# A change to a kernel

A Trainium2 kernel in raw Bass. Each change is traced through the code before it is run; then its result is given, and at the end why.

## The inputs

From the reference program:

~~~python
kernel_name = 'mk_gnn_resnorm_d4_gnn_r64_5759e9'
~~~

The reference program's inputs, by name, type and shape:

~~~text
x: float32 [100000, 32]
src: int32 [25000]
dst: int32 [25000]
edge_attr3_2x32: float32 [25000, 2, 32]
edge_attr_3: float32 [25000, 3]
edge_attr_32: float32 [25000, 32]
edge_weight: float32 [25000]
L0_gnn_w1: float32 [1, 64]
L0_gnn_b1: float32 [64]
L0_gnn_w2: float32 [64, 384]
L0_gnn_b2: float32 [384]
L2_gnn_W1: float32 [96, 64]
L2_gnn_b1: float32 [64]
L2_gnn_W2: float32 [64, 32]
L2_gnn_b2: float32 [32]
L3_gnn_W1: float32 [32, 32]
L3_gnn_b1: float32 [32]
L3_gnn_W2s: float32 [32, 64]
L3_gnn_b2s: float32 [64]
L3_gnn_W2d: float32 [32, 64]
L3_gnn_b2d: float32 [64]
L3_gnn_attn: float32 [1, 2, 32]
~~~

## The kernel

This version passes the check below. Parts that the changes do not touch are left out, as marked.

~~~python
from contextlib import ExitStack
from functools import partial
from math import pi, sqrt
import concourse.bass as bass
from concourse import mybir
N_NODES, FEAT = 100000, 32
N_EDGES = 25000
P = 128
T = -(-N_EDGES // P)
E_PAD = P * T
FULL = N_EDGES // T
EVEN = FULL // 16 * 16
# ... lines 13 to 15 left out
HI = -(-(N_NODES >> LOG_LO) // 16) * 16
# ... lines 17 to 26 left out
ENDS = 8
# ... lines 28 to 33 left out
SLOTS = 2
# ... lines 35 to 43 left out
EARLY = CHUNKS - 1
# ... lines 45 to 50 left out
D_ROWS = 60
D_CHUNKS = N_NODES // (P * D_ROWS)
D_TAIL = N_NODES - D_CHUNKS * P * D_ROWS
TAIL_P, TAIL_ROWS = D_TAIL // 4, 4
NODE_STEPS = 3
N_WEIGHT_LOADS = 20
UNIT_ROWS = 12
D_UNITS = D_ROWS // UNIT_ROWS
PLAIN = 2
X_SLOTS, XP_SLOTS = 2, 3
DST_FIRST = 1
COPIES_FIRST = (4, 2)
PAIRS_PER_COPY = 2
EW_SLOTS = 3
# ... lines 65 to 70 stand in the diff
    ALU, ACT, AX = mybir.AluOpType, mybir.ActivationFunctionType, mybir.AxisListType.X
    with ExitStack() as ctx:
        def sb(name, shape, dt=f32):
            return ctx.enter_context(nc.sbuf_tensor(name, shape, dt))
        def sem(name):
            return ctx.enter_context(nc.semaphore(name))
        def dram(name, shape, dt=f32):
            return nc.dram_tensor(name, shape, dt).ap()
        pos_table = dram("pos_table", (HI * P, 1))
# ... lines 80 to 89 left out
        def edge_rows(words, width):
            return words[:, 0:T * width].rearrange("p (t f) -> p t f", f=width)
# ... lines 92 to 100 left out
        def carver(of):
            at = [0]
            def carve(parts, *dims, dt=f32):
# ... lines 104 to 107 left out
                view = of[0:parts, at[0]:at[0] + words]
# ... lines 109 to 160 left out
        end_col = sb("end_col", [P, 32])
# ... lines 162 to 167 left out
        gw2 = sb("gw2", [HF + 1, 2 * HF])
        gtmp = sb("gtmp", [HF + 1, HF])
        attn_rep = sb("attn_rep", [P, HF])
        gw1 = sb("gw1", [P, P])
        gw3 = sb("gw3", [HF + 1, FEAT])
        gb1 = sb("gb1", [P, FEAT])
        gb1c = sb("gb1c", [P, FEAT])
        nodes_w = sb("nodes_w", [P, 2 * P])
        nodes_t = sb("nodes_t", [P, P])
# ... lines 177 to 182 stand in the diff
        src_rows = [sem(f"src_rows_{c}") for c in range(CHUNKS)]
        dst_rows = [sem(f"dst_rows_{c}") for c in range(CHUNKS)]
        pos_rows = sem("pos_rows")
        x_loaded, x_stored = [sem(f"x_loaded_{k}") for k in range(X_SLOTS)], [sem(f"x_stored_{k}") for k in range(XP_SLOTS)]
        node_pos_in, x_copied = sem("node_pos_in"), sem("x_copied")
        var_ready, std_ready = sem("var_ready"), sem("std_ready")
        centered, squared = sem("centered"), sem("squared")
        ends_ready, ends_turned = sem("ends_ready"), sem("ends_turned")
        carry_ready, carry_turned = sem("carry_ready"), sem("carry_turned")
# ... lines 192 to 203 left out
        zeros_stored, count_ready, count_turned = sem("zeros_stored"), sem("count_ready"), sem("count_turned")
        short_ready = sem("short_ready")
        few_done, more_done, rest_done = sem("few_done"), sem("more_done"), sem("rest_done")
        hop_done, hop_more, hop_rest = sem("hop_done"), sem("hop_more"), sem("hop_rest")
        first_hop_ready, first_hop_out = sem("first_hop_ready"), sem("first_hop_out")
        sums2_in = [sem(f"sums2_in_{c}") for c in range(CHUNKS)]
        short_in = sem("short_in")
        acc_ready = sem("acc_ready")
        sums_in = [sem(f"sums_in_{c}") for c in range(CHUNKS)]
        n_loaded = [sem(f"n_loaded_{s}") for s in range(SLOTS)]
        n_turned, n_xt, n_mm = sem("n_turned"), sem("n_xt"), sem("n_mm")
        n_bank = sem("n_bank")
        n_var, n_std, n_z, n_zsq, n_out = sem("n_var"), sem("n_std"), sem("n_z"), sem("n_zsq"), sem("n_out")
        n_stored = [sem(f"n_stored_{s}") for s in range(SLOTS)]
        ea_in = sem("ea_in")
        e_cat, e_turned, e_catT = sem("e_cat"), sem("e_turned"), sem("e_catT")
        e_h, e_hT, e_v, e_vused = sem("e_h"), sem("e_hT"), sem("e_v"), sem("e_vused")
        a_cat, a_turned, a_catT, a_mm = sem("a_cat"), sem("a_turned"), sem("a_catT"), sem("a_mm")
        a_act, a_used = sem("a_act"), sem("a_used")
        quad_rows = [[sem(f"quad_rows_{k}_{s}") for s in range(SLOTS)] for k in (3, 4)]
        rf_in = [sem(f"rf_in_{s}") for s in range(SLOTS)]
        exp_req, exp_done = sem("exp_req"), sem("exp_done")
        res_mm, res_used = sem("res_mm"), sem("res_used")
# ... lines 227 to 250 left out
        x_in = cv(P, X_SLOTS, D_ROWS, FEAT)
        cv = carver(A_sum[:].rearrange("p t f -> p (t f)"))
        x_out = cv(P, XP_SLOTS, D_ROWS, FEAT + 1)
        cv = carver(work_flat)
        n_x = cv(P, SLOTS, D_ROWS, FEAT)
        n_o = cv(P, SLOTS, D_ROWS, FEAT)
        n_q = cv(P, SLOTS, D_ROWS, FEAT)
        n_s = cv(P, SLOTS * 4, D_ROWS)
        n_xT = small2[:].rearrange("p a t -> p (a t)")[:, 0:SLOTS * 3 * P].rearrange("p (s w) -> p s w", s=SLOTS)
        cv = carver(A_sum[:].rearrange("p t f -> p (t f)"))
        keys, top, top_i = cv(P, 3, T), cv(P, 3, TOP), cv(P, 3, TOP, dt=i32)
        kept, run, before, run_end, spare = cv(P, T), cv(P, T), cv(P, T), cv(P, T), cv(P, TOP)
# ... lines 263 to 270 left out
        unit = cv(P, T, 5)
# ... lines 272 to 307 left out
        def bcast(ap, n):
            return ap.unsqueeze(len(ap.shape)).to_broadcast(list(ap.shape) + [n])
# ... lines 310 to 313 left out
        def pipeline(eng, *steps, after={}, loop=False, head=0):
            lag = len(steps) - 1
            def turn(i, parity):
                for k, step in enumerate(steps):
                    if step is None or isinstance(i, int) and not 0 <= i - k < QUADS:
                        continue
                    step(i - k, (parity - k) % SLOTS)
            i = 0
            while i < QUADS + lag:
                end = min([t for t in after if t >= i] + [QUADS - 1]) + 1
                pairs = (end - i) // 2
                if loop and i > lag + head and i % 2 == 0 and pairs > 1:
                    with eng.Fori(i // 2, i // 2 + pairs) as pair:
                        turn(pair * 2, 0)
                        turn(pair * 2 + 1, 1)
                    i += 2 * pairs
                else:
                    turn(i, i % 2)
# ... lines 332 to 338 left out
        def quad_of(turn):
            if isinstance(turn, int) and turn < END_QUADS:
                return QUADS - END_QUADS + turn
            return turn - END_QUADS
# ... lines 343 to 348 left out
        HOOKS = dict(soft_max=12, exp_scores=13, weights=13, exp_rows=14, normalise=15, turn=16, take_turned=17, product=18,
                     take_product=19, sums=20, add=21, square=22, variance=23, root=24, scale=25)
        def in_time(hooks):
            after, late = {}, []
            last = QUADS + SLOTS - 1
            timed = [(CHUNK_QUADS * c + HOOKS[name], partial(part, c)) for name, part, chunks in hooks for c in chunks]
# ... lines 355 to 360 left out
        def in_turn(*steps):
            for i in range(CHUNKS + len(steps) - 1):
                for k, step in enumerate(steps):
# ... lines 364 to 370 left out
        NODE_PAIRS = [(0, 3, False), (3, 4, False), (4, 5, False), (5, D_CHUNKS // 2, True)]
        assert D_CHUNKS % 2 == 1 and D_UNITS % 2 == 1
        def node_chunks(eng, body, first, last, tail):
            if first == 0:
                body(0, 0, 0, P, D_ROWS)
                body(1, 0, 1, P, D_ROWS)
                first = 1
            if last > first:
                with eng.Fori(first, last) as i:
                    body(i * 2, i, 0, P, D_ROWS)
                    body(i * 2 + 1, i, 1, P, D_ROWS)
            if tail:
                body(D_CHUNKS - 1, D_CHUNKS // 2, 0, P, D_ROWS)
                body(D_CHUNKS, D_CHUNKS // 2, 1, TAIL_P, TAIL_ROWS)
        def node_rows(ap, c, parts):
            if parts == P:
                return ap[bass.ds(c * (P * D_ROWS), P * D_ROWS), :].rearrange("(p r) f -> p r f", p=P)
            return ap[D_CHUNKS * P * D_ROWS:N_NODES, :].rearrange("(p r) f -> p r f", p=parts)
        def node_units(slot, n_rows):
            if n_rows == TAIL_ROWS:
                return [(0, slot, TAIL_ROWS)]
            return [(j, (slot + j) % SLOTS, UNIT_ROWS) for j in range(D_UNITS)]
        block = ctx.enter_context(nc.Block())
        @block.sync
        def _(sp):
# ... lines 396 to 433 left out
            def x_parts(c):
                return (P, D_ROWS) if c < D_CHUNKS else (TAIL_P, TAIL_ROWS)
            def load_x(c):
                parts, n_rows = x_parts(c)
                if c >= X_SLOTS:
                    sp.wait_ge(x_copied, c - X_SLOTS + 1)
                sp.dma_start(x_in[0:parts, c % X_SLOTS, 0:n_rows, :], node_rows(x, c, parts)).then_inc(x_loaded[c % X_SLOTS], 16)
            def store_x(c):
                parts, n_rows = x_parts(c)
                sp.wait_ge(x_copied, c + 1)
                sp.dma_start(node_rows(x_pos, c, parts), x_out[0:parts, c % XP_SLOTS, 0:n_rows, :]
# ... lines 445 to 454 left out
            full_rows = D_CHUNKS * P * D_ROWS
            sp.dma_start(node_pos[:, 0:D_CHUNKS * D_ROWS].rearrange("p (c r) -> p c r", r=D_ROWS),
                         pos_table[0:full_rows, :].rearrange("(c p r) a -> p c (r a)", p=P, r=D_ROWS)).then_inc(node_pos_in, 16)
            sp.dma_start(node_pos[0:TAIL_P, D_CHUNKS * D_ROWS:D_CHUNKS * D_ROWS + TAIL_ROWS],
                         pos_table[full_rows:N_NODES, :].rearrange("(p r) a -> p (r a)", r=TAIL_ROWS)).then_inc(node_pos_in, 16)
            for c in range(D_CHUNKS + 1):
                store_x(c)
                if c + X_SLOTS <= D_CHUNKS:
                    load_x(c + X_SLOTS)
            def exchange(k, of, order=range(CHUNKS)):
                for i, c in enumerate(order):
                    sp.wait_ge(table_ready, parts_until(k) - CHUNKS + i + 1)
                    sp.dma_start(chunk(tables[k].rearrange(main3, t=T), c), chunk(of, c)).then_inc(table_stored, 16)
            def load_nodes(c, half, slot, parts, n_rows):
                sp.wait_ge(n_turned, c * D_UNITS + D_UNITS)
                sp.dma_start(n_x[0:parts, slot, 0:n_rows, :], node_rows(x, c, parts)).then_inc(n_loaded[slot], 16)
# ... lines 471 to 473 left out
            node_chunks(sp, load_nodes, 0, 1, False)
            exchange(0, tmp_wide)
            ahead = [1] + [last + 1 for _, last, _ in NODE_PAIRS[:2]] + [D_CHUNKS // 2]
            node_chunks(sp, load_nodes, ahead[0], ahead[1], False)
# ... lines 478 to 483 left out
            node_chunks(sp, load_nodes, ahead[1], ahead[2], False)
# ... lines 485 to 489 left out
            node_chunks(sp, load_nodes, ahead[2], ahead[3], True)
# ... lines 491 to 526 left out
        def _(pool):
# ... lines 528 to 593 left out
            for k in range(XP_SLOTS):
                pool.wait_ge(x_stored[k], 16 * len(range(k, D_CHUNKS + 1, XP_SLOTS)))
# ... lines 596 to 659 left out
            for k in (3, 4):
                pool.wait_ge(table_stored, 16 * parts_until(k))
                pool.wait_ge(gather_ok, k + 2)
                for q in range(QUADS):
# ... lines 664 to 672 left out
                    first = 4 * (quad_of(q) if k == 3 else q)
                    gather(lambda t: A_src[:, t, :], tables[k], pos_i, edge_limit, lambda t: here,
                           range(first, first + 4))
            for slot in range(SLOTS):
                pool.wait_ge(n_stored[slot], 16 * (D_CHUNKS // 2 + 1))
            for i, c in enumerate(LAST_ORDER):
# ... lines 679 to 685 left out
        def _(act):
# ... lines 687 to 692 left out
            def norm_steps(of, squares=A_sum, order=range(CHUNKS), scale=1.0 / FEAT, bias=eps_t):
                base = done["norm"] * CHUNKS
                done["norm"] += 1
                def square(i):
                    act.wait_ge(f_centered, base + i + 1)
                    nc.scalar.activation(chunk(squares, order[i]), chunk(of, order[i]), ACT.Square).then_inc(f_squared, 1)
# ... lines 699 to 705 left out
            def next_square(of):
                done["square"] += 1
                act.wait_ge(centered, done["square"])
                nc.scalar.activation(A_sum[:], of[:], ACT.Square).then_inc(squared, 1)
# ... lines 710 to 721 left out
            def copy_x(c):
                parts, n_rows = (P, D_ROWS) if c < D_CHUNKS else (TAIL_P, TAIL_ROWS)
                to = x_out[0:parts, c % XP_SLOTS, 0:n_rows, :]
# ... lines 725 to 730 left out
                nc.scalar.copy(to[:, :, FEAT], node_pos[0:parts, c * D_ROWS:c * D_ROWS + n_rows])
                nc.scalar.copy(to[:, :, 0:FEAT], x_in[0:parts, c % X_SLOTS, 0:n_rows, :]).then_inc(x_copied, 1)
            act.wait_ge(ew_turned, 1)
            nc.scalar.copy(ew_rows[:, 0, :], banks[0][:, 0:P])
            nc.scalar.copy(ew_rows[0:T - P, 1, :], banks[1][0:T - P, 0:P]).then_inc(ew_copied, 1)
# ... lines 736 to 745 left out
            copies = list(range(D_CHUNKS + 1))
# ... lines 747 to 759 left out
                nc.scalar.activation(hidT[:, slot, :], ew_all[:, q % EW_SLOTS, slot * 2 * P:(slot + 1) * 2 * P], ACT.Relu,
                                     bias=b1col[:], scale=w1col[:]).then_inc(hid_ready, 1)
                if slot == 1 and q + EW_SLOTS < QUADS:
                    act.wait_ge(hid_ready, u + 1 + SLOTS)
                    load_ew(q + EW_SLOTS)
                if copies and u % PAIRS_PER_COPY == 1:
                    copy_x(copies.pop(0))
            norm(A_dst, ONE_VAR / FEAT, one_eps)
            act.wait_ge(gather_ok, 2)
# ... lines 769 to 775 stand in the diff
                slot, parts, u = unit_sizes(c, j)
# ... lines 777 to 793 stand in the diff
                var, dev = n_s[0:parts, 4 * slot, 0:n_rows], n_s[0:parts, 4 * slot + 1, 0:n_rows]
                def node_root(k, scale, eps):
                    act.wait_ge(n_var, c * 2 + k)
                    nc.scalar.activation(dev, var, ACT.Sqrt, scale=scale, bias=eps[0:parts]).then_inc(n_std, 1)
                def node_square(half):
                    rows = slice(half * (n_rows // 2), (half + 1) * (n_rows // 2))
                    act.wait_ge(n_z, 2 * c + half + 1)
                    nc.scalar.activation(n_q[0:parts, slot, rows, :], n_o[0:parts, slot, rows, :],
                                         ACT.Square).then_inc(n_zsq, 1)
                def node_store():
                    node_root(2, 1.0 / FEAT, eps_t)
                    act.wait_ge(n_out, c + 1)
                    act.dma_start(node_rows(out, c, parts), n_o[0:parts, slot, 0:n_rows, :]).then_inc(n_stored[slot], 16)
                return [lambda: node_root(1, THREE_VAR / FEAT, three_eps), lambda: node_square(0), lambda: node_square(1),
                        node_store]
            def nodes(first, last_pair, tail):
                chunks = list(range(2 * first, 2 * last_pair)) + ([D_CHUNKS - 1, D_CHUNKS] if tail else [])
# ... lines 811 to 825 stand in the diff
            next_root(1.0)
            for window in NODE_PAIRS[1:]:
                nodes(*window)
            next_square(A_src)
            next_root(TWO_VAR / FEAT, two_eps)
            next_root(THREE_VAR / FEAT, three_eps)
            norm(A_dst)
            for slot in range(SLOTS):
                act.wait_ge(n_stored[slot], 16 * (D_CHUNKS // 2 + 1))
            act.sem_inc(e_catT, SLOTS)
            act.sem_inc(e_hT, SLOTS)
            def copy_turned(q, slot):
                act.wait_ge(e_turned, q + (1 + SLOTS))
                act.wait_ge(e_h, q + 1)
                nc.scalar.copy(catT[:, slot, :], banks[slot][0:96, :]).then_inc(e_catT, 1)
# ... lines 841 to 862 left out
            def copy_turned3(q, slot):
                act.wait_ge(a_turned, q + (1 + SLOTS))
                act.wait_ge(a_mm, q + 1)
                nc.scalar.copy(catT3[:, slot, :], banks[slot][0:HF + 1, :]).then_inc(a_catT, 1)
            def slope(q, slot):
# ... lines 868 to 872 left out
                nc.scalar.copy(A_dst[:, bass.ds(q * 4, 4), :], banks[4 + slot][:, 0:P].rearrange("p (t f) -> p t f", f=FEAT)
# ... lines 874 to 889 left out
            def take_turned(width, n):
                act.wait_ge(msg_turned, n)
                if width > 512:
                    nc.scalar.copy(msgT[:, 512:width], banks[7][:, 0:width - 512])
                width = min(width, 512)
                nc.scalar.copy(msgT[:, 0:width], banks[6][:, 0:width]).then_inc(msg_T, 1)
            def take_product(columns, n):
                act.wait_ge(msg_mm, n)
                to = A_msg[:, columns, :].rearrange("p t f -> p (t f)")
                width = min(to.shape[1], 512)
                if to.shape[1] > 512:
                    nc.scalar.copy(to[:, 512:], banks[7][:, 0:to.shape[1] - 512])
                nc.scalar.copy(to[:, 0:width], banks[6][:, 0:width]).then_inc(msg_out, 1)
            def take_sums(c):
# ... lines 904 to 910 left out
                nc.scalar.copy(run_same[:, :, 1:], mid(same[:, columns_of(c)], FEAT))
                nc.scalar.copy(sums_rows[:, 16:], banks[7][:, 0:MSG - 512].rearrange("p (t f) -> p t f", f=FEAT))
                nc.scalar.copy(sums_rows[:, 0:16], banks[6][:].rearrange("p (t f) -> p t f", f=FEAT)).then_inc(msg_out, 1)
            def columns_of(c):
                return slice(c * GATHER_CHUNK, (c + 1) * GATHER_CHUNK)
            first, early = slice(0, ENDS), range(EARLY)
# ... lines 917 to 935 left out
            with act.Else():
# ... lines 937 to 950 left out
                take_product(first, EARLY + 2)
# ... lines 952 to 957 left out
        def _(pe):
            def turn(out_ap, in_ap, n):
                return nc.tensor.transpose(out_ap, in_ap, ident[0:n, 0:n])
            seams = {"n": 0}
            def seam(width):
                seams["n"] += 1
                pe.wait_ge(ends_ready, 3 + seams["n"])
                turn(banks[6][0:width, 0:P], end_col[:, 0:width], P).then_inc(ends_turned, 1)
                pe.wait_ge(carry_ready, seams["n"])
                turn(banks[7][:, 0:width], seam_shift[0:width, :], width).then_inc(carry_turned, 1)
            pe.wait_ge(consts_ready, 1)
            half = HI // 2
            pe.wait_ge(digits_ready, 1)
            for h in range(2):
                nc.tensor.matmul(banks[6 + h][:, 0:half], zero_hot[:], iota16[:, 0:half], start=True, stop=False)
            pe.sem_inc(onehots_used, HIST_SLOTS)
            for i in range(T // GATHER_CHUNK):
                for k in range(HIST_UNITS):
# ... lines 976 to 978 left out
                    for j in range(2):
                        for h in range(2):
                            last = nc.tensor.matmul(banks[6 + h][:, 0:half], lo_hot[:, 2 * slot + j, :],
                                                    hi_hot[:, 2 * slot + j, h * half:(h + 1) * half],
                                                    start=False, stop=False)
                    last.then_inc(onehots_used, 1)
            for h in range(2):
                last = nc.tensor.matmul(banks[6 + h][:, 0:half], zero_hot[:], iota16[:, 0:half], start=False, stop=True)
            last.then_inc(counted, 1)
            pe.wait_ge(loaded_edges, 96)
            turn(banks[0][:, 0:P], ew[:, 0:P], P)
            turn(banks[1][0:T - P, 0:P], ew[:, P:T], P).then_inc(ew_turned, 1)
            pe.wait_ge(count_copied, 1)
            for h in range(2):
                of = node_count[:, h * half:(h + 1) * half]
                nc.tensor.matmul(banks[2 + h][:, 0:half], upto, of, start=True, stop=True)
                last = nc.tensor.matmul(banks[4 + h][:, 0:half], all_ones, of, start=True, stop=True)
            last.then_inc(summed, 1)
            pe.wait_ge(pos_f_ready, 1)
            for k in range(7):
                n = min(P, HI - k * P)
                last = turn(banks[4 + k // 4][0:n, (k % 4) * P:(k % 4 + 1) * P], pos_f[:, k * P:k * P + n], P)
# ... lines 1001 to 1005 left out
            turn(banks[6][0:1, 0:P], end_col[:, 0:1], P).then_inc(ends_turned, 1)
# ... lines 1007 to 1020 left out
                                                w2fold[:], start=True, stop=True)
                    last.then_inc(radial_ready, 1)
            for i in range(SHORT_AFTER * GATHER_CHUNK // 4):
                radial_pair(i)
            pe.wait_ge(count_ready, 1)
            turn(banks[6][0:1, P:2 * P], most_edges[:], P)
            turn(banks[6][0:1, 0:P], spare[:, 0:1], P).then_inc(count_turned, 1)
            for i in range(SHORT_AFTER * GATHER_CHUNK // 4, QUADS):
                radial_pair(i)
# ... lines 1030 to 1060 stand in the diff
                    pe.wait_ge(count_ready, 2)
                    turn(banks[6][0:1, 0:P], end_col[:, 0:1], P).then_inc(count_turned, 1)
            seam(32)
            pe.sem_inc(e_turned, SLOTS)
            pe.sem_inc(e_h, SLOTS)
            pe.sem_inc(e_v, SLOTS)
            def turn_cat(q, slot):
                pe.wait_ge(e_cat, q + 1)
                pe.wait_ge(e_catT, q + 1)
                for j in range(4):
                    last = turn(banks[slot][0:96, j * P:(j + 1) * P], cat[:, slot, j, :], P)
# ... lines 1072 to 1090 left out
            def turn_cat3(q, slot):
                pe.wait_ge(a_cat, q + 1)
                pe.wait_ge(a_catT, q + 1)
                for j in range(4):
                    last = turn(banks[slot][0:HF + 1, j * P:(j + 1) * P], cat3[:, slot, j, :], P)
# ... lines 1096 to 1109 left out
            def turn_messages(first_column, n_quads, n):
# ... lines 1111 to 1113 left out
                for k in range(n_quads):
                    t = first_column + 4 * k
                    last = turn(banks[6 + k // 4][:, k % 4 * P:(k % 4 + 1) * P],
# ... lines 1117 to 1125 left out
            after, late = in_time([("turn", lambda c: turn_messages(c * GATHER_CHUNK, CHUNK_QUADS, c + 1), early),
# ... lines 1127 to 1142 left out
        def _(v):
            ends_reg = []
            count = {"norm": 0, "seq": 0, "root": 0, "square": 0, "ends": 0, "turned": 0, "carry": 0}
            def step(ins):
                count["seq"] += 1
                ins.then_inc(dve_seq, 1)
                v.wait_ge(dve_seq, count["seq"])
# ... lines 1150 to 1160 left out
            def total(o, a, op=ALU.add):
                return v.tensor_reduce(out=o, in_=a, axis=AX, op=op)
# ... lines 1163 to 1167 left out
            def norm_steps(a, make, finish, squares=A_sum, order=range(CHUNKS), centered=False):
                base = count["norm"] * CHUNKS
                count["norm"] += 1
                def center(i):
# ... lines 1172 to 1176 left out
                    step(total(chunk(stat, c), chunk(a, c)))
                    step(ts(chunk(stat, c), chunk(stat, c), -1.0 / FEAT, ALU.mult))
                    tt(chunk(a, c), chunk(a, c), bcast(chunk(stat, c), FEAT), ALU.add).then_inc(f_centered, 1)
                def variance(i):
                    c = order[i]
                    v.wait_ge(f_squared, base + i + 1)
                    total(chunk(stat, c), chunk(squares, c)).then_inc(f_var, 1)
# ... lines 1184 to 1191 left out
            def seam(to, width, state_row, carry_row, mask, op0, op1, first, back=False, columns=None):
                e = 0 if back else to.shape[1] - 1
                count["ends"] += 1
                done(v.tensor_copy(end_col[:, 0:width], to[:, e, :]), ends_ready, count["ends"])
                v.wait_ge(ends_turned, count["ends"])
                w = slice(0, width)
                flip = slice(None, None, -1) if back else slice(None)
                step(v.tensor_tensor_scan(out=seam_state[w, flip], data0=rows[w, state_row, flip],
                                          data1=banks[6][w, 0:P][:, flip], initial=first, op0=op0, op1=op1))
                edge = P - 1 if back else 0
                step(v.memset(seam_shift[w, edge:edge + 1], first))
# ... lines 1203 to 1210 left out
                def add_carry(at):
                    for f in range(width):
                        last = stt(to[:, at, f], mask[:, at], carry[:, f:f + 1], to[:, at, f], op0, op1)
                    step(last)
                def add_carry_few(at):
                    by_mask = carried[:, :, w]
                    step(tt(by_mask, bcast(mask[:, at], width), mid(carry[:, w], ENDS), op0))
# ... lines 1218 to 1228 left out
            def scan(to, of, mask, op0, op1, first, back=False):
                flip = slice(None, None, -1) if back else slice(None)
                for f in range(of.shape[2]):
                    last = v.tensor_tensor_scan(out=to[:, flip, f], data0=mask[:, 0:of.shape[1]][:, flip], data1=of[:, flip, f],
                                                initial=first, op0=op0, op1=op1)
# ... lines 1234 to 1273 left out
            for h, at in enumerate(halves):
# ... lines 1275 to 1278 left out
            for h, at in enumerate(halves):
# ... lines 1280 to 1300 left out
            for k, e in enumerate((T - 1, 0)):
# ... lines 1302 to 1313 left out
            total(end_col[:, 2:3], in_first[:])
            step(total(end_col[:, 3:4], in_final[:]))
            count["ends"] += 1
            done(tt(end_col[:, 0:1], end_col[:, 2:3], end_col[:, 3:4], ALU.max), ends_ready, count["ends"])
            v.wait_ge(ends_turned, count["ends"])
            step(total(end_col[0:1, 1:2], banks[6][0:1, 0:P], ALU.max))
            step(v.tensor_copy(n_ends[:], end_col[0:1, 1:2]))
# ... lines 1321 to 1329 left out
            step(total(most_edges[:], std[:], ALU.max))
            v.wait_ge(loaded_edges, 96)
            step(tt(rel_sq, rel_t, rel_t, ALU.mult))
            root(total(stat[:], rel_sq))
            for to, of in ((0, 1), (1, 2), (2, 0), (3, 1), (4, 2)):
                ins = tt(unit[:, :, to], rel_t[:, :, of], std[:], ALU.mult)
# ... lines 1336 to 1365 left out
            for w, n in ((gw1, P), (gw3, HF + 1)):
                step(total(end_col[0:n, 0:1], w[0:n, :]))
                step(ts(end_col[0:n, 0:1], end_col[0:n, 0:1], -1.0 / FEAT, ALU.mult))
                if w is gw3:
                    step(ts(gw3[:], gw3[:], end_col[0:n, 0:1], ALU.add))
                else:
                    for k in range(4):
                        q = slice(32 * k, 32 * k + 32)
                        ins = ts(gw1[q, q], gw1[q, q], end_col[q, 0:1], ALU.add)
                    step(ins)
            step(total(end_col[:, 0:1], gb1[:]))
            step(ts(end_col[:, 0:1], end_col[:, 0:1], -1.0 / FEAT, ALU.mult))
            step(ts(gb1c[:], gb1[:], end_col[:, 0:1], ALU.add))
# ... lines 1379 to 1382 left out
            def make_short():
# ... lines 1384 to 1416 left out
                done(total(spare[:, 0:1], kept), count_ready, 1)
                v.wait_ge(count_turned, 1)
                step(total(spare[0:1, 8:10], banks[6][0:1, 0:2 * P].rearrange("p (a b) -> p a b", a=2), ALU.max))
# ... lines 1420 to 1468 left out
            for c in range(CHUNKS):
# ... lines 1470 to 1472 left out
                n3 = unit[:, cols, 0:3].unsqueeze(2).to_broadcast([P, GATHER_CHUNK, 8, 3])
                a4 = vec_a.rearrange("p t (v i) -> p t v i", i=3)
                def n_rows(k):
                    return bcast(unit[:, cols, k:k + 3], 8)
# ... lines 1477 to 1484 left out
                step(total(ff[:, :, 8:16], a4))
                step(tt(crossed, n_rows(1), f_rows(2), ALU.mult))
                step(tt(a4r, n_rows(2), f_rows(1), ALU.mult))
                step(tt(crossed, crossed, a4r, ALU.subtract))
                for i in range(GATHER_CHUNK // 4):
                    for slot in range(SLOTS):
# ... lines 1491 to 1494 left out
                        at, two = bass.ds(t_in, 2), all_banks[:, 2 + 2 * slot:4 + 2 * slot, :]
# ... lines 1496 to 1506 left out
                    for slot in range(SLOTS):
                        v.wait_ge(radial_used, i * 2 + (c * GATHER_CHUNK // 2 + slot + 1 + SLOTS))
                        at, mine = bass.ds(i * 4 + 2 * slot, 2), prod[:, 2 * slot:2 * slot + 2, :]
                        total(path_sums[:, at, :], mine.rearrange("p j (a b) -> p j a b", b=16)).then_inc(prod_used, 1)
                v.wait_ge(prod_used, (c + 1) * GATHER_CHUNK // 2 + SLOTS)
                n_first = unit[:, cols, 0:3].unsqueeze(2).to_broadcast([P, GATHER_CHUNK, 8, 3])
# ... lines 1513 to 1534 left out
            def nodes(c, half, slot, parts, n_rows):
                n_unit = len(node_units(slot, n_rows))
                def s(k):
                    return n_s[0:parts, 4 * slot + k, 0:n_rows]
                o, q = n_o[0:parts, slot, 0:n_rows, :], n_q[0:parts, slot, 0:n_rows, :]
                var, dev, r = s(0), s(1), s(2)
                def nroot(k, ins):
                    done(ins, n_var, c * 2 + k)
                    v.wait_ge(n_std, c * 2 + k)
                    nstep(v.reciprocal(r, dev))
                n_in = [0]
                def nstep(ins):
                    n_in[0] += 1
# ... lines 1548 to 1554 stand in the diff
                    tt(o[:, rows, :], o[:, rows, :], mid(gb1c[0:parts], n_rows // 2), ALU.add).then_inc(n_z, 1)
                v.wait_ge(n_zsq, 2 * c + 1)
                total(var[:, halves[0]], q[:, halves[0], :])
                v.wait_ge(n_zsq, 2 * c + 2)
                nroot(2, total(var[:, halves[1]], q[:, halves[1], :]))
                assert n_in[0] == NODE_STEPS
                done(tt(o, o, bcast(r, FEAT), ALU.mult), n_out, c + 1)
            n = v.value_load(n_short[0:1, 0:1], min_val=0, max_val=T)
            def first_hop(width):
                a_sum, by = A_sum[:, 0:width, :], bcast(dinv_short[:, 0:width], FEAT)
                v.tensor_copy(idx_next[:], msg_wide[:, :, FEAT].bitcast(i32))
                step(scan(a_sum, msg_wide[:, 0:width, 0:FEAT], same_short, ALU.mult, ALU.add, 0.0))
                seam(a_sum, FEAT, 0, 1, in_first_short, ALU.mult, ALU.add, 0.0)
                done(tt(a_sum, a_sum, by, ALU.mult), first_hop_ready, 1)
                tt(tmp_wide[:, 0:width, 0:FEAT], a_sum, by, ALU.mult)
            def second_list():
                step(v.tensor_copy(idx_f, idx_next[:, 0:FEW]))
                step(ts(kept2, idx_f, SKIP / 2, ALU.is_lt))
                step(tt(kept2, kept2, ends_row, ALU.max))
                step(v.memset(kept2[:, 0:1], 1.0))
                done(total(end_col[:, 0:1], kept2), count_ready, 2)
                ts(keys2[:, 0, :], slot_key, 32767.0, ALU.add)
                step(ts(idx_f, idx_f, 32767.0, ALU.min))
                step(tt(keys2[:, 0, :], keys2[:, 0, :], idx_f, ALU.subtract))
                step(scan1(run2, kept2, same_short[:, 0:FEW]))
                step(ts(flag2, run2, 1.0, ALU.is_equal))
                step(stt(flag2, edges_in, 2.0, flag2, ALU.mult, ALU.add))
                tt(keys2[:, 1, :], slot_key, flag2, ALU.add)
                step(tt(keys2[:, 2, :], slot_key, end_column, ALU.add))
                step(tt(keys2, keys2, mid(kept2, 3), ALU.mult))
                step(scan1(row2, kept2, slot_ones))
                step(ts(row2, row2, row_base[:], ALU.add, float(-1 - SKIP), ALU.add))
                step(ts(run2, run2, 0.0, ALU.is_gt))
                step(tt(row2, row2, run2, ALU.mult))
                ts(tmp_wide[:, 0:FEW, FEAT].bitcast(i32), row2, float(SKIP), ALU.add)
                for r in range(FEW2 // 8):
                    at = slice(8 * r, 8 * r + 8)
                    for k in range(3):
                        ins = v.max(out=top2[:, k, at], in_=keys2[:, k, :])
                    step(ins)
                    for k in range(3):
                        ins = v.match_replace(out=keys2[:, k, :], in_to_replace=top2[:, k, at], in_values=keys2[:, k, :],
                                              imm_value=0.0)
                    step(ins)
                step(v.tensor_copy(top2_i, top2))
                few = slice(0, FEW2)
                step(ts(bits2, top2_i[:, 0, :], 32767, ALU.bitwise_and))
# ... lines 1602 to 1632 left out
                v.tensor_copy(dinv2[:, few], std[:, few])
                v.tensor_copy(idx2[:, few], idx2_new)
                step(v.memset(msg_wide[:, few, :], 0.0))
                v.memset(msg_wide[:, few, FEAT].bitcast(i32), SKIP).then_inc(gather_ok, 1)
                done(v.tensor_copy(stat[:, few], dinv2[:, few]), table_ready, parts_until(1))
            def second_hop(width, to_table):
                acc, by = A_tmp[:, 0:width, :], bcast(dinv2[:, 0:width], FEAT)
                v.tensor_copy(idx2[:, 0:width], msg_wide[:, 0:width, FEAT].bitcast(i32))
                step(scan(acc, msg_wide[:, 0:width, 0:FEAT], same2, ALU.mult, ALU.add, 0.0))
                if width == FEW2:
                    v.memset(A_msg[:, 0:width, :], 0.0).then_inc(gather_ok, 1)
                seam(acc, FEAT, 0, 1, in_first2, ALU.mult, ALU.add, 0.0)
                step(tt(acc, acc, by, ALU.mult))
                done(tt(to_table, acc, by, ALU.mult), table_ready, parts_until(2))
                if width == T:
                    v.wait_ge(table_stored, 16 * parts_until(2))
                    v.memset(A_msg[:, 0:width, :], 0.0).then_inc(gather_ok, 1)
            def third_hop(width):
                acc, msg, by = A_tmp[:, 0:width, :], A_msg[:, 0:width, :], bcast(dinv2[:, 0:width], FEAT)
                step(scan(msg, msg, same2, ALU.mult, ALU.add, 0.0))
                seam(msg, FEAT, 0, 1, in_first2, ALU.mult, ALU.add, 0.0)
                step(tt(msg, msg, by, ALU.mult))
                done(tt(acc, acc, msg, ALU.add), acc_ready, 1)
            node_chunks(v, nodes, *NODE_PAIRS[0])
            v.wait_ge(few_done, 16 * FEWEST)
            v.wait_ge(short_in, 1)
            v.wait_ge(msg_cleared, 1)
            before_it = dict(count)
            seq_after = count["seq"] + 100
            with v.If(n > FEW):
                first_hop(T)
                step(v.memset(stat[:], 1.0))
                done(v.memset(end_col[:, 0:1], float(T)), count_ready, 2)
                v.sem_inc(dve_seq, seq_after - count["seq"])
            count.update(before_it)
            with v.Else():
                first_hop(FEW)
                second_list()
                v.sem_inc(dve_seq, seq_after - count["seq"])
            assert count["seq"] < seq_after
            count.update(before_it)
            for name in ("ends", "carry"):
                count[name] += 1
            count["seq"] = seq_after
            v.wait_ge(count_turned, 2)
            step(total(end_col[0:1, 1:2], banks[6][0:1, 0:P], ALU.max))
            root(v.tensor_copy(n_short2[:], end_col[0:1, 1:2]))
            n2 = v.value_load(n_short2[0:1, 0:1], min_val=0, max_val=T)
            before_it = dict(count)
            seq_after = count["seq"] + 10
            with v.If(n2 > FEW2):
                use_short_list()
                v.sem_inc(dve_seq, seq_after - count["seq"])
            count.update(before_it)
            with v.Else():
                use_second_list()
                v.sem_inc(dve_seq, seq_after - count["seq"])
            count["seq"] = seq_after
            for k, hop in ((1, lambda width: second_hop(width, A_msg[:] if width == T else A_msg[:, FEW:FEW + FEW2, :])),
                           (2, third_hop)):
                node_chunks(v, nodes, *NODE_PAIRS[k])
# ... lines 1694 to 1701 left out
            node_chunks(v, nodes, *NODE_PAIRS[3])
            step(total(stat[:], A_src[:]))
# ... lines 1704 to 1715 left out
            done(total(stat[:], A_sum[:]), var_ready, count["root"])
# ... lines 1717 to 1734 left out
            for slot in range(SLOTS):
                v.wait_ge(n_stored[slot], 16 * (D_CHUNKS // 2 + 1))
# ... lines 1737 to 1740 left out
            def bring_rows(turn, slot):
                q = quad_of(turn)
                v.wait_ge(e_turned, turn + 1)
                v.tensor_copy(cat[:, slot, :, 32:64], quad(A_sum, q))
                v.tensor_copy(cat[:, slot, :, 64:96], quad(A_tmp, q))
                v.wait_ge(quad_rows[0][slot], turn * 32 + (64 - 32 * slot))
                tt(cat[:, slot, :, 0:32], quad(A_src, q), bcast(r1[:, bass.ds(q * 4, 4)], FEAT), ALU.mult).then_inc(e_cat, 1)
            def take(turn, slot):
                q = quad_of(turn)
                starts = isinstance(turn, int) and turn in (0, END_QUADS)
                rows_q = A_src[:, bass.ds(q * 4, 4), :]
                tt(rows_q, rows_q, bcast(r3[:, bass.ds(q * 4, 4)], FEAT), ALU.mult)
                v.wait_ge(e_v, turn + (1 + SLOTS))
                for j in range(4):
# ... lines 1755 to 1762 left out
                    done(ins, e_vused, turn * 4 + (j + 1 + 4 * SLOTS))
# ... lines 1764 to 1817 left out
            def score(q, slot):
# ... lines 1819 to 1825 left out
                total(quad_max[:, slot], en_rf, ALU.max)
                done(tt(leaky[:, slot], leaky[:, slot], mid(attn_rep[:], 4), ALU.mult), a_weighed, q + 1)
                tt(en_rf, en_rf, bcast(quad_max[:, slot], FEAT), ALU.subtract)
                total(quad(pair_a, q), leaky[:, slot].rearrange("p t (h f) -> p t h f", h=HEADS)).then_inc(a_used, 1)
            def forward(to, of, mask, lo, hi, op0, op1, first):
                for h in range(HEADS):
                    so_far = to[:, lo - 1, h:h + 1] if lo else first
# ... lines 1833 to 1846 left out
            def normalise(rows, columns, sums_to, n):
                v.wait_ge(w_exp, n)
                step(total(sums_to, heads(rows)))
# ... lines 1850 to 1918 left out
            first, early, by_chunk = slice(0, ENDS), range(EARLY), []
# ... lines 1920 to 1925 left out
            with v.If(long_reg > ENDS):
# ... lines 1927 to 1944 left out
                for n, c in enumerate((EARLY, *early)):
# ... lines 1946 to 1960 left out
            with v.Else():
# ... lines 1962 to 1975 left out
                normalise(first_rows, first, alpha[:, GATHER_CHUNK:, :], EARLY + 2)
                add_up(at, EARLY + 1)
                add_up(first, EARLY + 2)
# ... lines 1979 to 2002 left out
~~~

## The check

Each version is built for the chip and then run in the instruction-level simulator with its race detector on. The run must end, and the outputs must be finite and agree with the reference within bounds. A version can fail by a data race, a semaphore race, a deadlock, NaN or inf, wrong values, a read of memory that it has not written, or a refusal by the build. The simulator fills memory that was never written with NaN and refuses most reads of bytes that still belong to an earlier tile.

## Change 1, to the kernel above

~~~diff
--- before.py
+++ after.py
@@ -65,6 +65,8 @@
 QUADS_AHEAD = 8
 SLACK_PAIRS, PAIRS_CAP = 14, 84
 SLACK_HOTS = 30
+NODE_DEEP, NODE_LAG = 3, 2
+UNIT_WORDS = UNIT_ROWS * FEAT
 def gnn_kernel(nc, x, src, dst, r_feat, rel, edge_attr, edge_weight, w1, b1, w2, b2,
                m_w1, m_b1, m_w2, m_b2, g_w1, g_b1, g_w2s, g_b2s, g_w2d, g_b2d, attn, out):
     f32, i32, f16 = mybir.dt.float32, mybir.dt.int32, mybir.dt.float16
@@ -177,6 +179,12 @@
         zero_hot = sb("zero_hot", [P, P], f16)
         all_banks = ctx.enter_context(nc.psum_tensor("bank", [P, 8, 512], f32))
         banks = [all_banks[:, b, :] for b in range(8)]
+        node_banks = all_banks[:].rearrange("p b w -> p (b w)")
+        def node_turned(s):
+            return node_banks[:, s * UNIT_WORDS:(s + 1) * UNIT_WORDS]
+        def node_products(u, w):
+            at = (SLOTS + u % NODE_DEEP * 2 + w) * UNIT_WORDS
+            return node_banks[:, at:at + UNIT_WORDS]
         loaded_dst, loaded_src, loaded_edges = sem("loaded_dst"), sem("loaded_src"), sem("loaded_edges")
         loaded_w, pads_ready = sem("loaded_w"), sem("pads_ready")
         pool_seq, consts_ready, dve_seq = sem("pool_seq"), sem("consts_ready"), sem("dve_seq")
@@ -769,7 +777,7 @@
             nc.scalar.copy(msg_wide[:, FEW:T, 0:FEAT], same[:, 0:1].unsqueeze(2).to_broadcast([P, T - FEW, FEAT])).then_inc(msg_cleared, 1)
             next_root(1.0)
             act.sem_inc(n_xt, SLOTS)
-            act.sem_inc(n_bank, SLOTS)
+            act.sem_inc(n_bank, NODE_DEEP)
             def unit_sizes(c, j):
                 return c % SLOTS, P if c < D_CHUNKS else TAIL_P, c * D_UNITS + j
             def bring_rows(c, j, s, nr):
@@ -777,17 +785,17 @@
                 width = (nr // 4) * parts
                 act.wait_ge(n_turned, u + (1 + SLOTS * D_UNITS))
                 act.wait_ge(n_mm, u + 1)
-                nc.scalar.copy(n_xT[:, s, 0:width], banks[s][:, 0:width]).then_inc(n_xt, 1)
+                nc.scalar.copy(n_xT[:, s, 0:width], node_turned(s)[:, 0:width]).then_inc(n_xt, 1)
             def take_products(c, j, s, nr):
                 slot, parts, u = unit_sizes(c, j)
                 n, r = nr * FEAT, j * UNIT_ROWS
                 act.wait_ge(n_mm, u + (1 + SLOTS))
                 nc.scalar.activation(n_q[0:parts, slot, r:r + nr, :].rearrange("p r f -> p (r f)"),
-                                     banks[2 + s][0:parts, 0:n], ACT.Square)
+                                     node_products(u, 0)[0:parts, 0:n], ACT.Square)
                 if j == 0 and c >= SLOTS:
                     act.wait_ge(n_stored[slot], c // SLOTS * 16)
                 nc.scalar.copy(n_o[0:parts, slot, r:r + nr, :].rearrange("p r f -> p (r f)"),
-                               banks[4 + s][0:parts, 0:n]).then_inc(n_bank, 1)
+                               node_products(u, 1)[0:parts, 0:n]).then_inc(n_bank, 1)
             def node_norms(c):
                 slot = c % SLOTS
                 parts, n_rows = (P, D_ROWS) if c < D_CHUNKS else (TAIL_P, TAIL_ROWS)
@@ -811,15 +819,16 @@
                 units = [(c, *unit) for c in chunks
                          for unit in node_units(c % SLOTS, D_ROWS if c < D_CHUNKS else TAIL_ROWS)]
                 norms = []
-                for i in range(len(units) + 1):
+                for i in range(len(units) + NODE_LAG):
                     if i < len(units):
                         bring_rows(*units[i])
-                    if i:
-                        take_products(*units[i - 1])
                     if norms:
                         norms.pop(0)()
-                    if i and (i == len(units) or units[i][0] != units[i - 1][0]):
-                        norms += node_norms(units[i - 1][0])
+                    k = i - NODE_LAG
+                    if k >= 0:
+                        take_products(*units[k])
+                        if k + 1 == len(units) or units[k + 1][0] != units[k][0]:
+                            norms += node_norms(units[k][0])
                 for part in norms:
                     part()
             nodes(*NODE_PAIRS[0])
@@ -1030,31 +1039,37 @@
             seam(32)
             pe.sem_inc(n_mm, SLOTS)
             pe.sem_inc(n_turned, SLOTS * D_UNITS)
-            def nodes(c, half, slot, parts, n_rows):
-                pe.wait_ge(n_loaded[slot], half * 16 + 16)
-                units = node_units(slot, n_rows)
-                def turn_rows(j, s, nr):
+            def nodes(first, last_pair, tail):
+                chunks = list(range(2 * first, 2 * last_pair)) + ([D_CHUNKS - 1, D_CHUNKS] if tail else [])
+                units = [(c, *unit) for c in chunks
+                         for unit in node_units(c % SLOTS, D_ROWS if c < D_CHUNKS else TAIL_ROWS)]
+                def turn_rows(c, j, s, nr):
+                    slot, parts = c % SLOTS, P if c < D_CHUNKS else TAIL_P
+                    if j == 0:
+                        pe.wait_ge(n_loaded[slot], c // SLOTS * 16 + 16)
                     pe.wait_ge(n_xt, c * D_UNITS + (j + 1))
                     for k in range(nr // 4):
                         r = j * UNIT_ROWS + 4 * k
-                        last = turn(banks[s][:, k * parts:(k + 1) * parts],
+                        last = turn(node_turned(s)[:, k * parts:(k + 1) * parts],
                                     n_x[0:parts, slot, r:r + 4, :].rearrange("p r f -> p (r f)"), parts)
                     last.then_inc(n_turned, 1)
-                turn_rows(*units[0])
-                for j, s, nr in units:
-                    if j + 1 < len(units):
-                        turn_rows(*units[j + 1])
-                    u = c * D_UNITS + j
+                def products(c, j, s, nr):
+                    parts, u = P if c < D_CHUNKS else TAIL_P, c * D_UNITS + j
                     pe.wait_ge(n_xt, u + (1 + SLOTS))
                     pe.wait_ge(n_bank, u + 1)
                     for k in range(nr // 4):
                         for w in range(2):
-                            last = nc.tensor.matmul(banks[2 + 2 * w + s][0:parts, k * P:(k + 1) * P],
+                            last = nc.tensor.matmul(node_products(u, w)[0:parts, k * P:(k + 1) * P],
                                                     n_xT[:, s, k * parts:(k + 1) * parts],
                                                     nodes_w[:, w * P:(w + 1) * P], start=True, stop=True)
                     last.then_inc(n_mm, 1)
+                turn_rows(*units[0])
+                for i, unit in enumerate(units):
+                    if i + 1 < len(units):
+                        turn_rows(*units[i + 1])
+                    products(*unit)
             for first, last_pair, tail in NODE_PAIRS:
-                node_chunks(pe, nodes, first, last_pair, tail)
+                nodes(first, last_pair, tail)
                 if not tail:
                     seam(32)
                 if first == 0:
@@ -1548,7 +1563,7 @@
                     ins.then_inc(node_seq, 1)
                     v.wait_ge(node_seq, c * NODE_STEPS + n_in[0])
                 halves = [slice(half * (n_rows // 2), (half + 1) * (n_rows // 2)) for half in range(2)]
-                v.wait_ge(n_bank, c * D_UNITS + (n_unit + SLOTS))
+                v.wait_ge(n_bank, c * D_UNITS + (n_unit + NODE_DEEP))
                 nroot(1, total(var, q))
                 nstep(tt(o, o, bcast(r, FEAT), ALU.mult))
                 for rows in halves:
~~~

### Trace

**Step 1. The hunks.**
- Constants: `NODE_DEEP, NODE_LAG = 3, 2`, and `UNIT_WORDS` = 12·32 = 384.
- PSUM views: `node_banks` flattens 8 banks to 4096 words. `node_turned(s)` and `node_products(u, w)` replace `banks[s]`, `banks[2 + s]` and `banks[4 + s]`.
- ACT: the `n_bank` head start goes from 2 to 3. `bring_rows` and `take_products` read the new views, and `take_products` trails by two units, after the norm part.
- PE: the `Fori` body becomes an unrolled list per window. Turns run one unit ahead across chunk borders, under `n_loaded` and `n_xt`; products wait on `n_xt` and `n_bank`.
- DVE: the wait on `n_bank` adds `NODE_DEEP`.

**Step 2. Addresses.** `node_turned(0)` is words 0–383 and `node_turned(1)` is 384–767. Products start at (2 + 2(u%3) + w)·384:
- u%3=0: 768–1151 and 1152–1535.
- u%3=1: 1536–1919 and 1920–2303.
- u%3=2: 2304–2687 and 2688–3071.

The end is word 3072, so banks 0–5 are filled and banks 6 and 7 stay with `seam`. No two regions share a word.

**Step 3. Does one matmul straddle a bank?** Every start is a multiple of 128, and each full transpose or product writes 128 columns. Bank borders are multiples of 512, so each write stays in one bank. The tail has D_TAIL = 100000 − 99840 = 160, TAIL_P = 40 and one k, so it writes 40 turned columns and 128 product columns. That is also legal. ACT reads of 384 words may cross a bank; the Trainium skill's advanced details allow a multi-bank read on trn2.

**Step 4. Counts for the turned slot and xT.** u = 5c + j, and s = (slot + j)%2 = u%2.
- Turn u waits `n_xt` ≥ u+1. With head start 2, brings 0..u−2 are done, and u−2 was the last reader of that slot.
- Bring u waits `n_turned` ≥ u+11, which with head start 10 means turn u is done. It also waits `n_mm` ≥ u+1, so products 0..u−2 are done and n_xT[s] is free.

For u=0 and u=1 the head starts satisfy the reuse waits. For u=30 the turn needs `n_xt` 31, which is 29 brings, ending at 28. The last unit is c=13, u=65, and follows 64 without a gap.

**Step 5. Product depth.** Product u waits `n_bank` ≥ u+1. With head start 3, takes 0..u−3 are done, exactly the previous user of u%3. The take waits `n_mm` ≥ u+3, so product u is done. The DVE wait for c=0 is 5+3 = 8, which is five takes. For c=12 it is 60+8 = 68, or 65 takes, and for c=13 it is 65+1+3 = 69, or 66 takes. These agree.

**Step 6. Can the new lag lock?** PE order is turn 0, turn 1, product 0, turn 2, product 1, and so on. ACT order is bring 0, bring 1, bring 2, take 0, bring 3, take 1. Bring 2 needs product 0, which needs bring 0 and no take. Bring 3 needs product 1, likewise with no take. Product 3 needs take 0, already before bring 3. The middle repeats this. At a window end the two extra trips take the last two units, and PE needs no further bring. There is no cycle.

**Step 7. Norms under the lag.** If the last take of c falls on trip i, its four parts pop on i+1 to i+4, while takes of c+1 fill i+1 to i+5. Take (c+2, 0) on i+6 overwrites n_q after `node_store` waited `n_var` ≥ 2c+2, so DVE has finished its total. n_o additionally waits `n_stored[slot]` at (c+2)//2·16, which includes chunk c's store, issued on i+4. Chunk 12's four parts precede chunk 13's because they share one list. Chunk 13 waits `n_stored[1]` ≥ 96, six stores, from chunks 1 to 11.

**Step 8. Loads.** PE waits `n_loaded[slot]` ≥ c//2·16 + 16, equal to the old `half` form, with 112 for c=13. `load_nodes` waits `n_turned` ≥ 5c+5, meaning all turns of c−2 are done. The turn of the next chunk comes before product (c, 4), but the load does not depend on that product. The lookahead stops at the window's last unit, so it does not cross a seam.

**Step 9. Do neighbouring regions now share a bank between engines?** The old layout gave each slot a bank of its own, and the semaphores handed the whole bank over. In the new one bank 0 holds all of `node_turned(0)` and words 384–511 of `node_turned(1)`. On the first trips PE finishes turn 0 and increments `n_turned` to 11. ACT may then run `nc.scalar.copy(n_xT[:, s, 0:width], node_turned(s)[:, 0:width])`, reading bank 0. PE's next instruction group is turn 1. Its only new wait is `n_xt` ≥ 2, already met by the head start, and its k=0 transpose writes words 384–511, also in bank 0. Both cover partitions 0–127. Nothing orders ACT's read of bank 0 with PE's write of bank 0.

**Step 10. Are there more such pairs?** Bank 1 holds words 512–767 of `node_turned(1)` and words 768–1023 of product (0, 0). Product 0 waits `n_xt` ≥ 3, which is bring 0. Bring 1 then reads bank 1 once turn 1 is done, while PE writes product 0 k=0 at 768–895, in bank 1. Bank 4 is words 2048–2559: product (1, 1) ends in it at 2303 and product (2, 0) starts in it at 2304. Take 1 can read it while PE writes product 2. The overlap recurs through the node windows.

**Step 11. Does that matter if bytes are disjoint?** The Trainium skill's PSUM page says TensorE writing and ScalarE reading one bank × quadrant at once raises PSUM_COLLISION even at disjoint columns, and that the reader mostly gets wrong data. It calls for ordering by bank, not address. The written bits do no harm: a `start=True` clears bits but not data, and no node accumulation is open.

**Step 12. Earlier and later users of the banks.** `seam(32)` precedes the first node turns, and ACT adds `e_catT` only after all node work. The full radial drain lines are left out; no fault is shown there.

**Step 13. Weighing.** Word-level reuse, counts, lag, loads and bounds all close. What stays open is bank sharing between PE and ACT, met at unit 1 against unit 0. A detector comparing only bytes would let it through, and that is the main doubt. A detector that honours banks should report it first. The forecast is a PSUM bank conflict.

Verdict before the run: it fails with a data race (chance of passing: 42 in 100).

### Result

The version failed with a data race.

~~~text
PsumBankConflict: PSUM bank conflict (core 0): Activation READ(bank) and the earlier PE WRITE(bank) both use PSUM bank 0, partitions 0-31, and nothing orders them: the earlier instruction is PE instruction #622 and engine Activation is only synchronized with PE instructions through #621.
Prior Instruction I-6901 :  PE Matmult wait:S[n_xt]>=2 out=[dt.float32@bank_set+384:[[4096, 128], [1, 128]]] in=[dt.float32@ident_set:[[128, 128], [1, 128]], dt.float32@work_set+384:[[12544, 128], [1, 128]]] start_tensor_calc=True stop_tensor_calc=True is_transpose=True tile_size=(128, 128) tile_position=(0, 0) 
Current Instruction I-3841 : ACT TensorCopy wait:S[n_mm]>=1 out=[dt.float32@small2_set:[[784, 128], [1, 384]]] in=[dt.float32@bank_set:[[4096, 128], [1, 384]]]  update:S[n_xt]++1
~~~

## Trying a fix

Step 9 found it: ACT TensorCopy I-3841 reads bank 0, words 0-383, for unit 0 while PE transpose I-6901 writes words 384-511 for unit 1. Whole-bank regions also close step 10's pairs. Six banks outside the seams then hold two turned slots and two product pairs.

~~~diff
--- before.py
+++ after.py
@@ -66,6 +66,5 @@
 SLACK_PAIRS, PAIRS_CAP = 14, 84
 SLACK_HOTS = 30
-NODE_DEEP, NODE_LAG = 3, 2
-UNIT_WORDS = UNIT_ROWS * FEAT
+NODE_DEEP, NODE_LAG = 2, 2
 def gnn_kernel(nc, x, src, dst, r_feat, rel, edge_attr, edge_weight, w1, b1, w2, b2,
                m_w1, m_b1, m_w2, m_b2, g_w1, g_b1, g_w2s, g_b2s, g_w2d, g_b2d, attn, out):
@@ -180,10 +179,8 @@
         all_banks = ctx.enter_context(nc.psum_tensor("bank", [P, 8, 512], f32))
         banks = [all_banks[:, b, :] for b in range(8)]
-        node_banks = all_banks[:].rearrange("p b w -> p (b w)")
         def node_turned(s):
-            return node_banks[:, s * UNIT_WORDS:(s + 1) * UNIT_WORDS]
+            return banks[s]
         def node_products(u, w):
-            at = (SLOTS + u % NODE_DEEP * 2 + w) * UNIT_WORDS
-            return node_banks[:, at:at + UNIT_WORDS]
+            return banks[SLOTS + u % NODE_DEEP * 2 + w]
         loaded_dst, loaded_src, loaded_edges = sem("loaded_dst"), sem("loaded_src"), sem("loaded_edges")
         loaded_w, pads_ready = sem("loaded_w"), sem("pads_ready")
~~~

Turned slots own banks 0 and 1, products banks 2 to 5, and `n_xt` and `n_bank` hand each over whole. The third product pair goes; the unrolled PE order and two-unit lag stay. The risk is a lock at depth 2, but bring i needs product i-2, which needs only take i-4, issued two trips earlier. A fault hidden behind the first, in the reordered norms or left-out lines, is the remaining doubt. Chance of passing: 88 in 100.

The patched version passed the check.

The run confirms that whole banks close the reported conflict and that nothing else fails the check; the patched version was not run on a chip. The patch cures the fault and gives up the third product pair, while the unrolled order and the two-unit lag stay. The forecast's "which needs only take i-4" is too narrow: product i-2 also waits on `n_xt` for bring i-2, which ACT has issued already.

## Why change 1 failed

The rule, from the message and the Trainium skill's PSUM page, is that two engines are kept apart per bank and 32-partition quadrant, not per word. The kernel before the change was protected by `banks[s]`, `banks[2 + s]` and `banks[4 + s]`: each region had a bank to itself, so its semaphore handed the whole bank over.

A chip would be harmed if the two accesses overlap: the PSUM page measures PSUM_COLLISION for a TensorE write against a ScalarE read, disjoint columns included, and the reader mostly gets wrong data.

The trace in hindsight. Step 9 decided it, with step 11 for the rule. Step 9 named the very pair: turn 1's first transpose at word 384 with `n_xt` ≥ 2, against ACT's copy of `node_turned(0)`. The recount confirms the 384-word regions, the head starts 2, 10 and 3, unit 65 as the last, the DVE waits 8, 68 and 69, and the 112 and 96 of chunk 13.

The message settles the doubt of step 13: for two engines in PSUM the detector compares banks and 32-partition quadrants, not bytes. The pairs of step 10 (banks 1 and 4) follow from the code but were not reported, since the check stopped at the first; the patched version gives each region its own bank. Step 12 rested partly on left-out radial lines.

To carry over. When PSUM regions are repacked so that they no longer take whole banks, list which regions share a bank, and check that any two accesses from different engines (TensorE, ScalarE or VectorE) to one bank and quadrant are ordered, reads against reads included, even where no word overlaps.
